# A change to a kernel

A Trainium2 kernel in raw Bass. Each change is traced through the code before it is run; then its result is given, and at the end why.

## The inputs

From the reference program:

~~~python
kernel_name = 'mk_adaln_d1_jaxref_r2_8c51b6'
~~~

The reference program's inputs, by name, type and shape:

~~~text
L0_attn_x: float32 [1, 8192, 512]
L0_attn_A: float32 [512, 16, 16]
L0_attn_Bm: float32 [512, 16]
L0_attn_Cm: float32 [512, 16]
L0_attn_Dm: float32 [512]
L0_attn_ln_w: float32 [512]
L0_attn_ln_b: float32 [512]
L0_attn_W_out: float32 [512, 512]
L0_attn_b_out: float32 [512]
L0_ffn_Win: float32 [512, 64]
L0_ffn_bin_: float32 [64]
L0_ffn_W1: float32 [64, 16]
L0_ffn_b1: float32 [64, 16]
L0_ffn_W2: float32 [64, 16]
L0_ffn_b2: float32 [64]
L0_ffn_Wout: float32 [64, 512]
L0_ffn_bout: float32 [512]
L0_c: float32 [1, 512]
L0_wmod: float32 [512, 3072]
~~~

## The kernel

This version passes the check below. Parts that the changes do not touch are left out, as marked.

~~~python
import numpy as np
import concourse.bass as bass
from concourse import mybir
from contextlib import ExitStack
P = 128
D = 512
T = 8192
NS = 16
L = P
NC = T // L
GC = P // NS
NG = D // GC
HALVES = 2
HG = NG // HALVES
HD = D // HALVES
OCT = HG // 8
LEVELS = 7
PW = L
LW = L // 2
H0 = L - NC
SCANS = 6
STEPS = LEVELS * OCT
SSTEPS = SCANS * OCT
HSTEPS = STEPS + SSTEPS
QB = D // P
M = 64
INNER = 16
EPS = 1e-5
TPS = 4
NT = NC // TPS
TPU = 2
NU = NC // TPU
UW = TPU * P
XS = 11
XF = 7
FP = 2
LAG = 6
BR = 32
RELU_RING = 4
XR = 14
XC = 6
CB = 8
NB = NC // CB
MOD_STEP = 8
TR = 4
AHEAD = 2
LNB = 4
KS = 16
LNA = 8
BDR = 4
BW = 4 * NS
QD = range(0, P, BW)
def adaln_ssm_kernel(nc, x_in, A_in, Bm_in, Cm_in, Dm_in, lnw_in, lnb_in, Wo_in, bo_in,
# ... lines 54 to 56 left out
    ALU = mybir.AluOpType
    ACT = mybir.ActivationFunctionType
    AX = mybir.AxisListType
    kscr = nc.dram_tensor("kernel_taps", [D, 2 * L], f32, kind="Internal").ap()
# ... lines 61 to 63 left out
    with ctx:
        def sb(name, shape, dt=f32):
            return ctx.enter_context(nc.sbuf_tensor(name, shape, dt))
        def sem(name):
            return ctx.enter_context(nc.semaphore(name))
        XY = sb("XY", [P, NB, D // 2, CB, 2])
        def column(c):
            return XY[:, c // CB, :, c % CB, :]
        def rows_of(ap):
            return ap.rearrange("p (i a) -> p i a", a=2)
        def pair_of(i):
            return XY[:, :, i, :, :].rearrange("p b c a -> p b (c a)")
        def channel(d):
            return XY[:, :, d // 2, :, d % 2]
        def flat_block(b):
            return XY[:, b, :, :, :].rearrange("p i c a -> p (i c a)")
        A0 = sb("arenaA", [P, 8736])
        PV = A0[:, 0:HG * 144].rearrange("p (g w) -> p g w", w=144)
        WP = A0[:, 4608:4608 + HG * 129].rearrange("p (g w) -> p g w", w=129)
        C0 = sb("arenaC", [P, 8192])
        BDs = C0[:, 0:2048].rearrange("p (r g m) -> p r g m", r=BDR, g=8)
        BDTs = C0[:, 2048:4096].rearrange("p (r g m) -> p r g m", r=BDR, g=8)
        UR = C0[:, 4096:5120]
        ROWS = sb("ROWS", [P, 4, D])
        ident = sb("ident", [P, P])
        bcs = sb("bcs", [P, 256])
        mask8 = sb("mask8", [P, GC])
        par = sb("par", [P, 2])
        par4 = sb("par4", [P, 4])
        ST = sb("ST", [P, 3, NC])
        ccol = sb("ccol", [P, QB])
        DmT = sb("DmT", [P, QB])
# ... lines 96 to 98 left out
        half_neg = sb("half_neg", [P, 8])
        CA1, SA, GA, GB = (ROWS[:, i, :] for i in range(4))
        mean_x, rstd_x, nmr_x = (ST[:, i, :] for i in range(3))
        wm = [flat_block(4 + i // 2)[:, (i % 2) * 2048:(i % 2 + 1) * 2048].rearrange("p (k n) -> p k n", k=QB) for i in range(6)]
        crep = GB.rearrange("p (k m) -> p k m", k=4)
        bcn = bcs[:, 0:128]
        CST = bcs[:, 0:128]
        BCT = bcs[:, 128:256]
        CM = UR.rearrange("p (g c) -> p g c", c=4 * GC)
        Uring = C0[:, 5120:6144].rearrange("p (r w) -> p r w", r=2)
        ktz = C0[:, 6144:6656].rearrange("p (b w) -> p b w", b=2)
        BDH = UR.rearrange("p (r h c) -> p r h c", r=4, h=4)
        Tring = [C0[:, c:c + GC * L].rearrange("p (h i) -> p h i", h=GC) for c in (5120, 6144, 7168, 1024)]
        xst = [C0[:, 5120 + r * D:5120 + (r + 1) * D] for r in range(XC)]
        xst += [flat_block(NB - 1)[:, r * D:(r + 1) * D] for r in range(XR - XC)]
        def slot(c):
            return c % XR if c < NC - 2 else c - (NC - 2)
        def turn(c):
            return 16 * (c // XR + 1) if c < NC - 2 else 16 * ((NC - 3) // XR + 2)
        ktu = C0[:, 6656:6912].rearrange("p (b w) -> p b w", b=2)
# ... lines 119 to 143 left out
        SB = b1f[:, 128:192]
        casa = sb("casa", [P, 2 * QB])
# ... lines 146 to 156 left out
        PS = ctx.enter_context(nc.psum_tensor("PS", [P, 8, 512], f32))
        def pv_ps(r):
            return PS[:, 2 * r:2 * r + 2, :].rearrange("p b (s w) -> p (b s) w", w=128)
        def w_ps(r):
            return PS[:, 4 + r, :].rearrange("p (g w) -> p g w", w=64)
        S = {}
        for name in ("consts", "ident_r", "ld_c", "ld_bc", "ld_A", "ld_small", "silu_r", "crep_r", "mod_mm", "mod_ev",
                     "bct_mm", "bct_ev", "par_r", "pad_r", "v0_r", "w0_r",
                     "bn_r", "rst_r", "xh_r", "dchain", "pchain", "em_r", "pick_r", "cst_mm", "cst_ev", "parca_r", "suf_r",
                     "ksa_r", "ktt_mm", "ktt_ev", "yb_mm", "yb_ev", "sv_r",
                     "bdp_r", "bdt_r", "lvl_mm", "lvl_ev", "scan_h", "cm_r", "kz_r", "tz_r", "k_mm", "w128_mm", "w128_ev", "kt_r", "k_saved",
                     "ut_mm", "ut_ev", "u_mm", "u_ev", "bdh_r", "o_mm", "t_mm", "y_ev", "bz_r",
                     "ld_wo", "wo_tr", "wo_ev", "ld_w", "prep_r", "prep_mm",
                     "ty_mm", "gelu_r", "o1_mm", "x2_r", "yst", "yr_r", "yh_r", "x2st", "x2rs", "xh2_r", "tx_mm", "xT_r",
                     "s_mm", "relu_r", "ffn_r", "o2_mm", "x3_r", "xres_r"):
            S[name] = sem(name)
        ld_wm = [sem(f"ld_wm{j}") for j in range(6)]
        x_ld = [sem(f"x_ld{r}") for r in range(XR)]
        t_ld = [sem(f"t_ld{r}") for r in range(TR)]
        xc_ld = [sem(f"xc_ld{r}") for r in range(XS)]
        x_st = [sem(f"x_st{r}") for r in range(XS)]
        MOD_ORDER = [1, 0, 4, 3, 2, 5]
        H_A, H_B = range(INNER // 2), range(INNER // 2, INNER)
        def tiles_of(n):
            return range(NC * n // STEPS, NC * (n + 1) // STEPS)
        block = ctx.enter_context(nc.Block())
        @block.sync
        def _(sp):
            with nc.allow_non_contiguous_dma(reason="columns of a few hundred elements"):
                sp.dma_start(ccol[:, :], c_in[0].rearrange("(k p) -> p k", p=P)).then_inc(S["ld_c"], 16)
                sp.dma_start(bcn[0:64, :], Bm_in.rearrange("(g c) n -> g (c n)", c=GC)).then_inc(S["ld_bc"], 16)
                sp.dma_start(bcn[64:128, :], Cm_in.rearrange("(g c) n -> g (c n)", c=GC)).then_inc(S["ld_bc"], 16)
                wv = wmod_in.rearrange("(k p) n -> p k n", p=P)
            Av = A_in.rearrange("(g c) n m -> (c n) g m", c=GC)
            def load_A(half):
                sp.dma_start(PV[:, :, PW:PW + NS], Av[:, half * HG:(half + 1) * HG, :]).then_inc(S["ld_A"], 16)
            load_A(0)
            with nc.allow_non_contiguous_dma(reason="columns of a few hundred elements"):
                sp.dma_start(DmT[:, :], Dm_in.rearrange("(k p) -> p k", p=P)).then_inc(S["ld_small"], 16)
                sp.dma_start(lnwb[:, 0:QB], lnw_in.rearrange("(k p) -> p k", p=P)).then_inc(S["ld_small"], 16)
                sp.dma_start(lnwb[:, QB:], lnb_in.rearrange("(k p) -> p k", p=P)).then_inc(S["ld_small"], 16)
            def load_x(c):
                if c >= XR:
                    sp.wait_ge(S["xh_r"], (c - XR if c < NC - 2 else NC - 8 + slot(c)) + 1)
                sp.dma_start(xst[slot(c)], x_t[:, c, :]).then_inc(x_ld[slot(c)], 16)
            for c in range(NC):
                load_x(c)
                if c >= XR - 1 and (c - XR + 1) % 3 == 0 and (c - XR + 1) // 3 < 6:
                    i = (c - XR + 1) // 3
                    j = MOD_ORDER[i]
                    sp.dma_start(wm[i], wv[:, :, j * D:(j + 1) * D]).then_inc(ld_wm[j], 16)
            def load_last_weights(g):
                with nc.allow_non_contiguous_dma(reason="columns of a few hundred elements"):
                    if g == 20:
                        sp.wait_ge(S["o_mm"], 2 * (NG - HG // 2))
                        sp.dma_start(WoN, Wo_in.rearrange("(o p) d -> p o d", p=P)).then_inc(S["ld_wo"], 16)
                    if g == 4:
                        sp.dma_start(WinS[:, :, :], Win_in.rearrange("(q p) m -> p q m", p=P)).then_inc(S["ld_w"], 16)
                    if g in (5, 6):
                        rows = slice(64 * (g - 5), 64 * (g - 4))
                        for dst, src in ((W1c, W1_in), (b1c, b1_in), (W2c, W2_in)):
                            sp.dma_start(dst[rows, :], src).then_inc(S["ld_w"], 16)
                    if g in (7, 8):
                        rows = slice(64 * (g - 7), 64 * (g - 6))
                        sp.dma_start(b2c[rows, :], b2_in.rearrange("(m a) -> m a", a=1)).then_inc(S["ld_w"], 16)
                        sp.dma_start(binc[rows, :], bin_in.rearrange("(m a) -> m a", a=1)).then_inc(S["ld_w"], 16)
                    if g == 11:
                        sp.wait_ge(S["lvl_mm"], HALVES * HSTEPS)
                        sp.dma_start(b1row, bo_in.partition_broadcast(P)).then_inc(S["ld_w"], 16)
                        sp.dma_start(b2row, bout_in.partition_broadcast(P)).then_inc(S["ld_w"], 16)
# ... lines 227 to 229 left out
            for half in range(HALVES):
                sp.wait_ge(S["kt_r"], 2 * (half + 1))
                sp.dma_start(kscr[half * HD:(half + 1) * HD, :].rearrange("(b p) w -> p b w", p=P), ktz).then_inc(S["k_saved"], 16)
                sp.wait_ge(S["k_saved"], KS * (half + 1))
                sp.wait_ge(S["u_mm"], 8 * (half + 1))
                sp.wait_ge(S["tz_r"], 2 * half + 1)
                for g in range(HG):
                    n = half * HG + g
                    if n >= TR:
                        sp.wait_ge(S["t_mm"], n - TR + 1)
                    if g == TR - 1:
                        sp.wait_ge(S["tz_r"], 2 * (half + 1))
                    row = (half * HG + g) * GC
                    upper = bass.AP(kscr.tensor, row * 2 * L, [[1, M], [2 * L, GC], [1, L]])
# ... lines 244 to 246 left out
                    if half == 0 and g == 2 * TR:
                        sp.wait_ge(S["lvl_ev"], HSTEPS)
                        sp.wait_ge(S["bdp_r"], HSTEPS)
                        load_A(1)
                    if half == HALVES - 1:
# ... lines 252 to 254 left out
            def load_unit(u):
                sp.dma_start(xr[u % XS], x_t[:, u * TPU:(u + 1) * TPU, :]).then_inc(xc_ld[u % XS], 16)
# ... lines 257 to 272 left out
        def _(gp):
            nch = [0]
            def chain(ins):
                nch[0] += 1
                ins.then_inc(S["pchain"], 1)
                gp.wait_ge(S["pchain"], nch[0])
# ... lines 279 to 290 left out
            def rstd_of(var, mean, rstd, nmr, w, done):
                chain(gp.tensor_scalar(rstd, var, EPS, 0.0, ALU.add, ALU.add))
                chain(gp.tensor_tensor(rstd, rstd, half_neg[:, 0:w], ALU.pow))
                chain(gp.tensor_tensor(nmr, mean, rstd, ALU.mult))
                gp.tensor_scalar(nmr, nmr, -1.0, 0.0, ALU.mult, ALU.add).then_inc(done, 1)
# ... lines 296 to 309 left out
            for half in range(HALVES):
# ... lines 311 to 346 left out
                for i in range(OCT, SSTEPS):
                    power_blocks(half, STEPS + i)
                    if i == SSTEPS // 2:
# ... lines 350 to 354 left out
                        ins.then_inc(S["tz_r"], 1)
                gp.wait_ge(S["bdt_r"], (half + 1) * HSTEPS)
                gp.memset(Tring[TR - 1][:, :, M:L], 0.0).then_inc(S["tz_r"], 1)
                for g in range(HG):
                    n = half * HG + g
                    if g % 8 == 0:
                        gp.wait_ge(S["scan_h"], half * SSTEPS + SSTEPS - OCT + g // 8 + 1)
                    if g >= 4:
                        gp.wait_ge(S["o_mm"], 4 * ((n - 4) // 2 + 1))
                    gp.tensor_tensor(BDH[:, g % 4, :, 1:NC], PV[:, g, H0:H0 + NC - 1].unsqueeze(1).to_broadcast([P, 4, NC - 1]),
                                     par4[:, :].unsqueeze(2).to_broadcast([P, 4, NC - 1]), ALU.mult).then_inc(S["bdh_r"], 1)
                    if half == 0 and g == HG - 6:
                        for i in range(AHEAD):
                            power_blocks(1, i)
            def rstd_y(v):
                gp.wait_ge(S["yst"], v + 1)
                if v >= 2:
                    gp.wait_ge(S["yh_r"], TPS * (v - 1))
                rstd_of(mvy[:, :, 1], mvy[:, :, 0], sy[:, v % 2, 0, :], sy[:, v % 2, 1, :], TPS, S["yr_r"])
            def residual(u):
                gp.wait_ge(xc_ld[u % XS], 16 * (u // XS + 1))
                for t in range(TPU):
                    c = TPU * u + t
                    chain(gp.tensor_scalar(tmp, xr[u % XS][:, t, :], rstd_x[:, c:c + 1], nmr_x[:, c:c + 1], ALU.mult, ALU.add))
                    chain(gp.tensor_tensor(tmp, tmp, Grow, ALU.mult))
                    gp.tensor_tensor(xr[u % XS][:, t, :], xr[u % XS][:, t, :], tmp, ALU.add).then_inc(S["xres_r"], 1)
                    gp.wait_ge(S["xres_r"], c + 1)
            gp.wait_ge(S["prep_r"], 2)
# ... lines 383 to 397 left out
        def _(act):
            act.wait_ge(S["ld_c"], 16)
            act.activation(ccol[:, :], ccol[:, :], ACT.Silu).then_inc(S["silu_r"], 1)
            act.wait_ge(S["bct_mm"], 1)
            act.activation(BCT, PS[:, 7, 0:128], ACT.Copy).then_inc(S["bct_ev"], 1)
            act.wait_ge(S["bct_ev"], 1)
            def normalise_x(c):
                act.wait_ge(S["rst_r"], c // LNB + 1)
                if c % CB == 0 and 4 <= c // CB < 7:
                    act.wait_ge(S["mod_mm"], 2 * (c // CB - 3))
                if c == NC - CB:
                    act.wait_ge(S["xh_r"], NC - CB)
                act.activation(column(c), rows_of(xst[slot(c)]), ACT.Identity, scale=rstd_x[:, c:c + 1],
                               bias=nmr_x[:, c:c + 1]).then_inc(S["xh_r"], 1)
            for half in range(HALVES):
                base = half * HSTEPS
                if half:
                    act.wait_ge(S["scan_h"], half * SSTEPS)
                act.activation(PV[:, :, PW - 1], BCT[:, half * HG:(half + 1) * HG], ACT.Copy).then_inc(S["v0_r"], 1)
                act.activation(WP[:, :, L], BCT[:, 64 + half * HG:64 + (half + 1) * HG], ACT.Copy).then_inc(S["v0_r"], 1)
                for c in tiles_of(0) if half == 0 else ():
                    normalise_x(c)
                for n in range(STEPS):
                    if half == 0 and n + 1 < STEPS:
                        for c in tiles_of(n + 1):
                            normalise_x(c)
                    k, o, r, w = n // OCT, n % OCT, (base + n) % 2, 2 ** (n // OCT)
                    if half == 0 and n == STEPS - 4:
                        act.wait_ge(S["cst_mm"], 1)
                        act.activation(CST, PS[:, 6, 0:128], ACT.Copy).then_inc(S["cst_ev"], 1)
                    if half and n == 0:
                        act.wait_ge(S["o_mm"], 2 * half * HG)
                        act.wait_ge(S["bdh_r"], half * HG)
                    act.wait_ge(S["lvl_mm"], base + n + 1)
                    act.activation(PV[:, 8 * o:8 * o + 8, PW:PW + NS], pv_ps(r)[:, :, LW:LW + NS], ACT.Copy)
                    act.activation(PV[:, 8 * o:8 * o + 8, PW - 2 * w:PW - w], pv_ps(r)[:, :, LW - w:LW], ACT.Copy)
                    act.activation(WP[:, 8 * o:8 * o + 8, L + 1 - 2 * w:L + 1 - w], w_ps(r)[:, :, LW - w:LW], ACT.Copy).then_inc(S["lvl_ev"], 1)
                act.wait_ge(S["w128_mm"], half + 1)
                act.activation(WP[:, :, 0], PS[:, 5, 0:HG], ACT.Copy).then_inc(S["w128_ev"], 1)
                for q in range(8):
                    n = 8 * half + q
                    act.wait_ge(S["ut_mm"], n + 1)
                    if q >= 2:
                        act.wait_ge(S["u_mm"], n - 1)
                    elif half:
                        act.wait_ge(S["t_mm"], half * HG)
                    act.activation(Uring[:, q % 2, :], PS[:, 6 + q % 2, :], ACT.Copy).then_inc(S["ut_ev"], 1)
                    if q == 5:
                        act.wait_ge(S["ktt_mm"], half + 1)
                        act.activation(kts, PS[:, 4, HD:2 * HD], ACT.Copy).then_inc(S["ktt_ev"], 1)
                act.wait_ge(S["yb_mm"], half + 1)
                act.wait_ge(S["sv_r"], half + 1)
                act.activation(PV[:, :, 0:GC], PS[:, 5, HD:2 * HD].rearrange("p (g h) -> p g h", h=GC), ACT.Copy).then_inc(S["yb_ev"], 1)
                for i in range(SSTEPS):
                    k, o, n = i // OCT, i % OCT, base + STEPS + i
                    r = n % 2
                    act.wait_ge(S["lvl_mm"], n + 1)
                    act.activation(PV[:, 8 * o:8 * o + 8, PW:PW + NS], pv_ps(r)[:, :, NC:NC + NS], ACT.Copy).then_inc(S["lvl_ev"], 1)
            def yhat(u):
                v = u * TPU // TPS
                act.wait_ge(S["yr_r"], v + 1)
                if u >= 1:
                    act.wait_ge(S["ty_mm"], 2 * u)
                for t in range(TPU):
                    i = (u * TPU + t) % TPS
                    act.activation(rows_of(hatY[:, t, :]), column(u * TPU + t), ACT.Identity, scale=sy[:, v % 2, 0, i:i + 1],
                                   bias=sy[:, v % 2, 1, i:i + 1]).then_inc(S["yh_r"], 1)
            def gelu(u, b):
                if u >= 2 and b == 0:
                    act.wait_ge(S["o1_mm"], TPU * (u - 1))
                act.wait_ge(S["ty_mm"], 2 * u + b + 1)
                for q in (2 * b, 2 * b + 1):
                    act.activation(zT[:, u % 2, q, :].rearrange("p (t i) -> p t i", i=P),
                                   PS[:, b, (q % 2) * UW:(q % 2 + 1) * UW].rearrange("p (t i) -> p t i", i=P)[:, :, ::-1],
                                   ACT.Gelu, scale=lnwb[:, q:q + 1], bias=lnwb[:, QB + q:QB + q + 1]).then_inc(S["gelu_r"], 1)
            def xhat2(u):
                act.wait_ge(S["x2rs"], u + 1)
                if u >= 1:
                    act.wait_ge(S["tx_mm"], 2 * u)
                for t in range(TPU):
                    act.activation(hatX[:, t, :], xr[u % XS][:, t, :], ACT.Identity, scale=s2[:, u % 2, 0, t:t + 1],
                                   bias=s2[:, u % 2, 1, t:t + 1]).then_inc(S["xh2_r"], 1)
            def x2_columns(u):
                if u >= 2:
                    act.wait_ge(S["s_mm"], u - 1)
                for b in range(2):
                    act.wait_ge(S["tx_mm"], 2 * u + b + 1)
                    act.activation(x2T[:, u % 2, 2 * b:2 * b + 2, :].rearrange("p q t -> p (q t)"), PS[:, b, :],
                                   ACT.Copy).then_inc(S["xT_r"], 1)
            def relus(p, hs):
                act.wait_ge(S["s_mm"], FP * (p + 1))
                for h in hs:
                    n = INNER * p + h
                    if n >= RELU_RING:
                        act.wait_ge(S["ffn_r"], n - RELU_RING + 1)
                    act.activation(rr[:, h % RELU_RING, :], PS[:, 5, 0:FP * P], ACT.Relu, scale=W1c[:, h:h + 1],
                                   bias=b1c[:, h:h + 1]).then_inc(S["relu_r"], 1)
            act.wait_ge(S["ld_small"], 48)
            act.wait_ge(S["prep_r"], 2)
            yhat(0)
# ... lines 498 to 516 left out
        def _(dve):
            nch = [0]
            def chain(ins):
                nch[0] += 1
                ins.then_inc(S["dchain"], 1)
                dve.wait_ge(S["dchain"], nch[0])
            dve.memset(WP[:, :, L + 1 - LW:L], 0.0).then_inc(S["pad_r"], 1)
            dve.wait_ge(S["silu_r"], 1)
            dve.tensor_copy(crep, ccol[:, :].unsqueeze(2).to_broadcast([P, QB, P])).then_inc(S["crep_r"], 1)
            dve.wait_ge(S["consts"], 3)
            for e in range(2):
                dve.reduce_sum(par[:, e:e + 1], mask8[:, e::2], AX.X).then_inc(S["par_r"], 1)
            for e in range(4):
                dve.reduce_sum(par4[:, e:e + 1], mask8[:, e::4], AX.X).then_inc(S["par_r"], 1)
            dve.wait_ge(S["par_r"], 6)
            dve.reduce_sum(em[:, 0:GC], ident[:, :].rearrange("p (j c) -> p c j", c=GC), AX.X).then_inc(S["em_r"], 1)
            dve.reduce_sum(em[:, GC:], ident[:, :].rearrange("p (j c) -> p j c", c=GC), AX.X).then_inc(S["em_r"], 1)
            dve.wait_ge(S["em_r"], 2)
            dve.tensor_copy(spread.rearrange("p (c n) -> p c n", n=NS), em[:, 0:GC].unsqueeze(2).to_broadcast([P, GC, NS])).then_inc(S["pick_r"], 1)
            def mod_rows(which):
                for i in which:
# ... lines 538 to 540 left out
                    if j in (1, 0):
                        row, col = (CA1, casa[:, 0:QB]) if j == 1 else (SA, casa[:, QB:])
                        chain(dve.tensor_scalar(row, src, 1.0 if j == 1 else 0.0, None, ALU.add))
                        chain(dve.tensor_tensor(GA.rearrange("p (q m) -> p q m", q=QB), row.rearrange("p (q m) -> p q m", q=QB),
                                                ident[:, :].unsqueeze(1).to_broadcast([P, QB, P]), ALU.mult))
                        dve.reduce_sum(col, GA.rearrange("p (q m) -> p q m", q=QB), AX.X).then_inc(S["mod_ev"], 1)
                        dve.wait_ge(S["mod_ev"], i + 1)
                    elif j in (2, 5):
# ... lines 549 to 557 left out
                        diag = GA.rearrange("p (q m) -> p q m", q=QB)
                        chain(dve.tensor_tensor(diag, src.rearrange("p (q m) -> p q m", q=QB),
                                                ident[:, :].unsqueeze(1).to_broadcast([P, QB, P]), ALU.mult))
                        ins = dve.reduce_sum(dst, diag, AX.X)
                        if j == 4:
                            chain(ins)
                            ins = dve.tensor_scalar(dst, dst, 1.0, None, ALU.add)
                        ins.then_inc(S["mod_ev"], 1)
                        dve.wait_ge(S["mod_ev"], i + 1)
            def stats_x(c):
                dve.wait_ge(x_ld[slot(c)], turn(c))
                if c >= 4:
                    dve.wait_ge(S["bn_r"], c - 3)
                chain(dve.bn_stats(bs6[:, c % 4, :], xst[slot(c)]))
                dve.bn_aggr(ST[:, 0:2, c], bs6[:, c % 4, :]).then_inc(S["bn_r"], 1)
            def power_mats(half, n):
                step = half * HSTEPS + n
                if step >= BDR:
                    dve.wait_ge(S["lvl_mm"], step - BDR + 1)
                dve.wait_ge(S["bdp_r"], step + 1)
                dve.transpose(BDTs[:, step % BDR, :, :], BDs[:, step % BDR, :, :]).then_inc(S["bdt_r"], 1)
            def y_out(n, g):
                dve.wait_ge(S["t_mm"], n + 1)
                if g == 0:
                    dve.wait_ge(S["yb_ev"], n // HG + 1)
                i = n * GC // 2
                for a in range(2):
                    dst = XY[:, :, i:i + GC // 2, :, a].rearrange("p b i c -> p i b c")
                    src = PS[:, g % 4, :].rearrange("p (i a b c) -> p a i b c", a=2, b=NB, c=CB)[:, a, :, :, :]
                    row = PV[:, g, a:GC:2].unsqueeze(2).unsqueeze(3).to_broadcast([P, GC // 2, NB, CB])
                    ins = dve.tensor_tensor(dst, src, row, ALU.add)
                ins.then_inc(S["y_ev"], 1)
            def split_row(row, dst, k):
                up = PS[:, 7, :]
                if k < 2:
                    chain(dve.tensor_copy(part, row))
                    chain(dve.tensor_copy(up, part))
                    chain(dve.scalar_tensor_tensor(out=row, in0=up, scalar=em[:, k:k + 1], in1=row, op0=ALU.mult, op1=ALU.add))
                else:
                    chain(dve.tensor_scalar(dst, row, em[:, 2:3], None, ALU.mult))
# ... lines 598 to 619 left out
                if g == 25:
                    chain(dve.tensor_tensor(WoutS, WoutN, GB, ALU.mult))
                if 26 <= g < 29:
                    split_row(b1row, bias1[:, :], g - 26)
                if 29 <= g < 32:
                    split_row(b2row, bias2, g - 29)
                if g == HG - 1:
                    dve.memset(bs6[:, 0, 0:1], 0.0).then_inc(S["prep_r"], 2)
                    dve.wait_ge(S["prep_r"], 2)
            for half in range(HALVES):
                base = half * HSTEPS
                for n in range(STEPS):
                    if n == 0 and half == 0:
                        for c in range(LNA):
                            stats_x(c)
                    if half == 0 or n >= AHEAD:
                        power_mats(half, n)
                    if half == 0:
                        for c in tiles_of(n):
                            if c + LNA < NC:
                                stats_x(c + LNA)
                        if n >= MOD_STEP + 1 and (n - MOD_STEP - 1) % 2 == 0 and (n - MOD_STEP - 1) // 2 < 6:
                            mod_rows([(n - MOD_STEP - 1) // 2])
                        if n == MOD_STEP + 12:
                            dve.tensor_tensor(picked.rearrange("p (s j) -> p s j", j=NS), casa[:, :].unsqueeze(2).to_broadcast([P, 2 * QB, NS]),
                                              em[:, GC:].unsqueeze(1).to_broadcast([P, 2 * QB, NS]), ALU.mult).then_inc(S["pick_r"], 1)
                for i in range(OCT):
                    power_mats(half, STEPS + i)
                if half == 0:
                    dve.wait_ge(S["cst_ev"], 1)
                    for a in range(2):
                        dve.tensor_scalar(parca[:, a, :], CST[:, 0:NG], par[:, a:a + 1], None, ALU.mult).then_inc(S["parca_r"], 1)
                dve.wait_ge(S["lvl_ev"], base + STEPS)
                sums = SB[:, half * HG:(half + 1) * HG]
                for o in range(OCT):
                    ins = dve.reduce_sum(sums[:, 8 * o:8 * o + 8], PV[:, 8 * o:8 * o + 8, 0:L], AX.X)
                chain(ins)
                dve.tensor_tensor(sums, sums, CST[:, NG + half * HG:NG + (half + 1) * HG], ALU.mult).then_inc(S["sv_r"], 1)
                dve.wait_ge(S["k_mm"], half + 1)
                dve.wait_ge(S["kz_r"], half + 1)
                if half == 0:
                    dve.wait_ge(S["ld_small"], 48)
                chain(dve.tensor_copy(ktu, PS[:, 4, 0:HD].rearrange("p (b w) -> p b w", b=2)))
                chain(dve.tensor_tensor(ktu[:, :, L - 1], ktu[:, :, L - 1], DmT[:, 2 * half:2 * half + 2], ALU.add))
                for b in range(2):
                    dve.tensor_scalar(ktz[:, b, 0:L], ktu[:, b, :], casa[:, 2 * half + b:2 * half + b + 1], None, ALU.mult).then_inc(S["kt_r"], 1)
                for b in range(2):
                    dve.tensor_scalar(ktsa[:, b, :], ktu[:, b, :], casa[:, QB + 2 * half + b:QB + 2 * half + b + 1], None,
                                      ALU.mult).then_inc(S["ksa_r"], 1)
                dve.wait_ge(S["parca_r"], 2)
                dve.wait_ge(S["sv_r"], half + 1)
                for q in range(8):
                    n = 8 * half + q
# ... lines 673 to 685 left out
                dve.wait_ge(S["u_ev"], 8 * (half + 1))
                for i in range(SSTEPS):
                    k, o, n = i // OCT, i % OCT, base + STEPS + i
                    if OCT <= i + 2 < SSTEPS:
                        power_mats(half, STEPS + i + 2)
                    if i >= 1:
                        scan_add(dve, S, PV, pv_ps, half, base, i - 1, ALU)
                scan_add(dve, S, PV, pv_ps, half, base, SSTEPS - 1, ALU)
                for g in range(HG):
                    if half == 0 and g == HG - 4:
                        for i in range(AHEAD):
                            power_mats(1, i)
                    if half == HALVES - 1 and 25 <= g < 25 + QB:
                        q = g - 25
                        dve.wait_ge(S["wo_tr"], q + 1)
                        dve.tensor_tensor(WoT[:, q, :], PS[:, 4 + 2 * (q % 2), :], GA, ALU.mult).then_inc(S["wo_ev"], 1)
                    y_out(half * HG + g, g)
                    if half == HALVES - 1:
                        last_weights(g)
# ... lines 705 to 717 left out
            def first_residual(u, t):
# ... lines 719 to 721 left out
                dve.wait_ge(S["xres_r"], n + 1)
                dve.tensor_tensor(x2, x2, PS[:, 2 + t, :], ALU.add).then_inc(S["x2_r"], 1)
                dve.wait_ge(S["x2_r"], n + 1)
                if u >= 1:
# ... lines 726 to 753 left out
            def second_residual(u):
                for t in range(TPU):
                    n = TPU * u + t
                    x3 = xr[u % XS][:, t, :]
                    dve.wait_ge(S["o2_mm"], n + 1)
                    dve.wait_ge(S["xh2_r"], n + 1)
                    dve.tensor_tensor(x3, x3, PS[:, 6 + t, :], ALU.add).then_inc(S["x3_r"], 1)
            dve.wait_ge(S["y_ev"], NG)
            y_stats(0, range(TPS))
# ... lines 763 to 780 left out
        def _(pe):
            pe.wait_ge(S["ident_r"], 1)
            pe.wait_ge(S["ld_bc"], 32)
            pe.transpose(PS[:, 7, 0:128], bcn, ident[:, :]).then_inc(S["bct_mm"], 1)
            pe.wait_ge(S["crep_r"], 1)
            pe.wait_ge(S["bct_ev"], 1)
            def mod_row(i):
                j = MOD_ORDER[i]
                pe.wait_ge(ld_wm[j], 16)
                if i:
                    pe.wait_ge(S["mod_ev"], i)
                for k in range(QB):
                    mm = pe.matmul(PS[:, 6 + i % 2, :], crep[:, k, :], wm[i][:, k, :], start=(k == 0), stop=(k == QB - 1))
                mm.then_inc(S["mod_mm"], 1)
            for half in range(HALVES):
                base = half * HSTEPS
                pe.wait_ge(S["v0_r"], 2 * (half + 1))
                pe.wait_ge(S["pad_r"], 2)
                for n in range(STEPS):
                    if half and n < 2:
                        pe.wait_ge(S["y_ev"], half * HG - 2 * (1 - n))
                    o, r = n % OCT, (base + n) % 2
                    b = (base + n) % BDR
                    if half == 0 and n >= MOD_STEP and (n - MOD_STEP) % 2 == 0 and (n - MOD_STEP) // 2 < 6:
                        mod_row((n - MOD_STEP) // 2)
                    if half == 0 and n == STEPS - 6:
                        pe.wait_ge(S["pick_r"], 2)
                        pe.matmul(PS[:, 6, 0:128], spread, picked, start=True, stop=True).then_inc(S["cst_mm"], 1)
                    pe.wait_ge(S["bdt_r"], base + n + 1)
                    if base + n >= 2:
                        pe.wait_ge(S["lvl_ev"], base + n - 1)
                    for j in range(8):
                        g = 8 * o + j
# ... lines 814 to 816 left out
                        for e in QD:
                            mm = pe.matmul(w_ps(r)[e:e + BW, j, 0:LW], BDs[e:e + BW, b, j, :], WP[e:e + BW, g, L + 1 - LW:L + 1],
                                           start=True, stop=True)
                    mm.then_inc(S["lvl_mm"], 1)
                pe.wait_ge(S["lvl_ev"], base + STEPS)
                pe.wait_ge(S["cm_r"], 4 * (half + 1))
                for b in range(2):
                    for m in range(4):
                        for e in range(4):
                            g = (4 * b + e) * 4 + m
                            mm = pe.matmul(PS[32 * e:32 * e + 32, 4, b * P:(b + 1) * P], CM[:, g, :], PV[:, g, 0:L],
                                           start=(m == 0), stop=(m == 3))
                mm.then_inc(S["k_mm"], 1)
                pe.wait_ge(S["bdt_r"], base + STEPS + OCT)
                for g in range(HG):
                    for e in QD:
                        mm = pe.matmul(PS[e:e + BW, 5, g:g + 1], BDs[e:e + BW, (base + STEPS + g // 8) % BDR, g % 8, :],
                                       WP[e:e + BW, g, L:L + 1], start=True, stop=True)
                mm.then_inc(S["w128_mm"], 1)
                def input_mats(q):
                    n = 8 * half + q
                    if q >= 2:
                        pe.wait_ge(S["ut_ev"], n - 1)
                    for i in range(4):
                        mm = pe.transpose(PS[:, 6 + q % 2, i * P:(i + 1) * P], PV[:, 4 * q + i, 0:L], ident[:, :])
                    mm.then_inc(S["ut_mm"], 1)
                if half == 0:
                    pe.wait_ge(S["cst_ev"], 1)
                    pe.wait_ge(S["xh_r"], NC)
                input_mats(0)
                for q in range(8):
# ... lines 848 to 853 left out
                    for i in range(4):
                        for e in range(4):
                            d = (half * HG + 4 * q + i) * GC + 2 * e
                            mm = pe.matmul(PS[32 * e:32 * e + 32, q % 4, i * P:(i + 1) * P],
                                           Uring[:, q % 2, i * P + 32 * e:i * P + 32 * e + 32], pair_of(d // 2),
                                           start=True, stop=True)
                    mm.then_inc(S["u_mm"], 1)
                    if q == 4:
                        pe.wait_ge(S["ksa_r"], 2 * (half + 1))
                        for b in range(2):
                            mm = pe.transpose(PS[:, 4, HD + b * P:HD + (b + 1) * P], ktsa[:, b, :], ident[:, :])
                        mm.then_inc(S["ktt_mm"], 1)
                pe.wait_ge(S["ktt_ev"], half + 1)
                pe.wait_ge(S["suf_r"], 1)
                pe.matmul(PS[:, 5, HD:2 * HD], suffix, kts, start=True, stop=True).then_inc(S["yb_mm"], 1)
                pe.wait_ge(S["u_ev"], 8 * half + 6)
                for i in range(SSTEPS):
                    k, o, n = i // OCT, i % OCT, base + STEPS + i
                    pe.wait_ge(S["bdt_r"], n + 1)
                    if i == 1:
                        pe.wait_ge(S["u_ev"], 8 * (half + 1))
                    if i >= 2:
                        pe.wait_ge(S["scan_h"], half * SSTEPS + i - 1)
                    for j in range(8):
                        g = 8 * o + j
                        for e in QD:
                            mm = pe.matmul(pv_ps(n % 2)[e:e + BW, j, 0:NS + NC], BDTs[e:e + BW, n % BDR, j, :],
                                           PV[e:e + BW, g, H0:PW + NS], start=True, stop=True)
                    mm.then_inc(S["lvl_mm"], 1)
                pe.wait_ge(S["scan_h"], (half + 1) * SSTEPS)
                pe.wait_ge(S["w128_ev"], half + 1)
                for g in range(HG):
                    n = half * HG + g
                    if half == HALVES - 1 and 24 <= g < 24 + QB:
                        q = g - 24
                        pe.wait_ge(S["ld_wo"], 16)
                        if q >= 2:
                            pe.wait_ge(S["wo_ev"], q - 1)
                        for o in range(QB):
                            mm = pe.transpose(PS[:, 4 + 2 * (q % 2), o * P:(o + 1) * P], WoN[:, o, q * P:(q + 1) * P], ident[:, :])
                        mm.then_inc(S["wo_tr"], 1)
                    if half == HALVES - 1 and g == 18:
                        pe.wait_ge(S["ld_w"], 16 * 15)
                        for r in range(2):
                            for q in range(QB):
                                mm = pe.matmul(PS[64 * r:64 * r + 64, 5, 0:1], WinS[:, q, :], cbsb[:, 4 + q:5 + q], start=(q == 0), stop=(q == QB - 1))
                        mm.then_inc(S["prep_mm"], 1)
                    if g == 0:
                        pe.wait_ge(S["bz_r"], half + 1)
                        pe.wait_ge(S["tz_r"], 2 * (half + 1))
                    if g % 2 == 0:
                        if g >= 4:
                            pe.wait_ge(S["y_ev"], n - 2)
                        pe.wait_ge(S["bdh_r"], n + 2)
                        for i in range(2):
                            if i:
                                pe.wait_ge(S["o_mm"], 2 * n + 2)
                            for e in range(2):
                                gi, ci = g + e, slice(256 * (i ^ e), 256 * (i ^ e) + 256)
                                ri = slice(BW * (i ^ e), BW * (i ^ e) + BW)
                                pe.matmul(PS[:, gi % 4, ci], WP[ri, gi, 0:L], BDH[ri, gi % 4, :, :], start=(i == 0), stop=False,
                                          skip_group_check=True).then_inc(S["o_mm"], 1)
                    pe.wait_ge(t_ld[n % TR], 32 * (n // TR + 1))
                    for h in range(GC):
                        for a in range(0, P, 64):
                            mm = pe.matmul(PS[a:a + 64, g % 4, h * NC:(h + 1) * NC], Tring[n % TR][:, h, a:a + 64], channel(n * GC + h),
                                           start=False, stop=(h == GC - 1), skip_group_check=True)
                    mm.then_inc(S["t_mm"], 1)
            pe.wait_ge(S["wo_ev"], QB)
            pe.wait_ge(S["y_ev"], NG)
            pe.wait_ge(S["prep_r"], 2)
            def t_y(u, b):
                pe.wait_ge(S["yh_r"], TPU * (u + 1))
                if u >= 3:
                    pe.wait_ge(S["xT_r"], 2 * (u - 3) + b + 1)
                elif u >= 1:
                    pe.wait_ge(S["gelu_r"], QB * (u - 1) + 2 * (b + 1))
                for q in (2 * b, 2 * b + 1):
                    for t in range(TPU):
                        i = (q % 2) * UW + t * P
                        mm = pe.transpose(PS[:, b, i:i + P], hatY[:, t, q * P:(q + 1) * P], ident[:, :])
                mm.then_inc(S["ty_mm"], 1)
            def out1(u, t, qs):
                n = TPU * u + t
                if t == 1 and qs[0] == 0 and u >= 1:
                    pe.wait_ge(S["x2_r"], n - TPU + 1)
                for q in qs:
                    if t == 0 and q % 2 == 0:
                        pe.wait_ge(S["gelu_r"], QB * u + q + 2)
                    mm = pe.matmul(PS[:, 2 + t, :], zT[:, u % 2, q, t * P:(t + 1) * P], WoT[:, q, :], start=(q == 0 and t == 1),
                                   stop=(q == QB - 1))
                if qs[-1] == QB - 1:
                    mm.then_inc(S["o1_mm"], 1)
            def bias_pair(u):
                if u >= 0:
                    pe.matmul(PS[:, 3, :], ones_bf[0:BR, :], bias1[0:BR, :], start=False, stop=False)
                if u + 1 < NU:
                    if u >= 0:
                        pe.wait_ge(S["x2_r"], TPU * u + 1)
                    pe.matmul(PS[:, 2, :], ones_bf[BR:2 * BR, :], bias1[BR:2 * BR, :], start=True, stop=False)
            def t_x(u, b):
                pe.wait_ge(S["xh2_r"], TPU * (u + 1))
                if u + 2 < NU:
                    pe.wait_ge(S["gelu_r"], QB * (u + 2) + 2 * (b + 1))
                else:
                    pe.wait_ge(S["xT_r"], 2 * (u - 1) + b + 1)
                for q in (2 * b, 2 * b + 1):
                    for t in range(TPU):
                        i = (q % 2) * UW + t * P
                        mm = pe.transpose(PS[:, b, i:i + P], hatX[:, t, q * P:(q + 1) * P], ident[:, :])
                mm.then_inc(S["tx_mm"], 1)
            def s_prod(u):
                pe.wait_ge(S["xT_r"], 2 * (u + 1))
                if u >= FP:
                    pe.wait_ge(S["relu_r"], INNER * (u // FP))
                for q in range(QB):
                    for t in range(TPU):
                        mm = pe.matmul(PS[M * t:M * t + M, 5, (u % FP) * P:(u % FP + 1) * P], WinS[:, q, :],
                                       x2T[:, u % 2, q, t * P:(t + 1) * P], start=(q == 0), stop=(q == QB - 1))
                mm.then_inc(S["s_mm"], 1)
            def out2(u):
                pe.wait_ge(S["ffn_r"], INNER * (u // FP + 1))
                if u >= 1:
                    pe.wait_ge(S["x3_r"], TPU * u)
                for t in range(TPU):
                    pe.matmul(PS[:, 6 + t, :], gS[M * t:M * t + M, (u // FP) % 2, (u % FP) * P:(u % FP + 1) * P],
                              WoutS[M * t:M * t + M, :], start=True, stop=False)
                for t in range(TPU):
                    r = BR * t
                    pe.matmul(PS[:, 6 + t, :], ones_bf[r:r + BR, :], bias2[r:r + BR, :], start=False, stop=True).then_inc(S["o2_mm"], 1)
# ... lines 984 to 1007 left out
def scan_add(dve, S, PV, pv_ps, half, base, i, ALU):
    k, o, n = i // OCT, i % OCT, base + STEPS + i
    w = 2 ** k
    dve.wait_ge(S["lvl_ev"], n + 1)
    st = PV[:, 8 * o:8 * o + 8, H0 + w:H0 + NC]
    dve.tensor_tensor(st, st, pv_ps(n % 2)[:, :, 0:NC - w], ALU.add).then_inc(S["scan_h"], 1)
_INS = ['L0_attn_x', 'L0_attn_A', 'L0_attn_Bm', 'L0_attn_Cm', 'L0_attn_Dm', 'L0_attn_ln_w', 'L0_attn_ln_b',
        'L0_attn_W_out', 'L0_attn_b_out', 'L0_ffn_Win', 'L0_ffn_bin_', 'L0_ffn_W1', 'L0_ffn_b1', 'L0_ffn_W2',
        'L0_ffn_b2', 'L0_ffn_Wout', 'L0_ffn_bout', 'L0_c', 'L0_wmod']
def kernel(**inputs):
# ... lines 1018 to 1023 left out
    for name in _INS:
        a = _np.ascontiguousarray(inputs[name])
        arrays[f"in_{name}"] = a
        args.append(nc.dram_tensor(f"in_{name}", a.shape, _mybir.dt.from_np(a.dtype), kind="ExternalInput").ap())
    res = nc.dram_tensor("out_0", (1, T, D), _mybir.dt.float32, kind="ExternalOutput").ap()
# ... lines 1029 to 1032 left out
~~~

## The check

Each version is built for the chip and then run in the instruction-level simulator with its race detector on. The run must end, and the outputs must be finite and agree with the reference within bounds. A version can fail by a data race, a semaphore race, a deadlock, NaN or inf, wrong values, a read of memory that it has not written, or a refusal by the build. The simulator fills memory that was never written with NaN and refuses most reads of bytes that still belong to an earlier tile.

## Change 1, to the kernel above

~~~diff
--- before.py
+++ after.py
@@ -105,6 +105,9 @@
         CST = bcs[:, 0:128]
         BCT = bcs[:, 128:256]
         CM = UR.rearrange("p (g c) -> p g c", c=4 * GC)
+        ones16, colm = C0[:, 3072:3200], C0[:, 3200:3216]
+        prod, mix = (C0[:, c:c + HG * NS].rearrange("p (g m) -> p g m", m=NS) for c in (3072, 3584))
+        Bk, Ck = (SA[:, 64 * i:64 * (i + 1)].rearrange("p (k n) -> p k n", n=NS) for i in range(2))
         Uring = C0[:, 5120:6144].rearrange("p (r w) -> p r w", r=2)
         ktz = C0[:, 6144:6656].rearrange("p (b w) -> p b w", b=2)
         BDH = UR.rearrange("p (r h c) -> p r h c", r=4, h=4)
@@ -164,7 +167,7 @@
                      "bct_mm", "bct_ev", "par_r", "pad_r", "v0_r", "w0_r",
                      "bn_r", "rst_r", "xh_r", "dchain", "pchain", "em_r", "pick_r", "cst_mm", "cst_ev", "parca_r", "suf_r",
                      "ksa_r", "ktt_mm", "ktt_ev", "yb_mm", "yb_ev", "sv_r",
-                     "bdp_r", "bdt_r", "lvl_mm", "lvl_ev", "scan_h", "cm_r", "kz_r", "tz_r", "k_mm", "w128_mm", "w128_ev", "kt_r", "k_saved",
+                     "bdp_r", "bdt_r", "lvl_mm", "lvl_ev", "scan_h", "cm_r", "kz_r", "tz_r", "k_mm", "ld_k0", "mix_r", "mix_mm", "kt_r", "k_saved",
                      "ut_mm", "ut_ev", "u_mm", "u_ev", "bdh_r", "o_mm", "t_mm", "y_ev", "bz_r",
                      "ld_wo", "wo_tr", "wo_ev", "ld_w", "prep_r", "prep_mm",
                      "ty_mm", "gelu_r", "o1_mm", "x2_r", "yst", "yr_r", "yh_r", "x2st", "x2rs", "xh2_r", "tx_mm", "xT_r",
@@ -201,6 +204,10 @@
                 sp.dma_start(xst[slot(c)], x_t[:, c, :]).then_inc(x_ld[slot(c)], 16)
             for c in range(NC):
                 load_x(c)
+                if c == XR - 1:
+                    with nc.allow_non_contiguous_dma(reason="columns of a few hundred elements"):
+                        for dst, src in ((Bk, Bm_in), (Ck, Cm_in)):
+                            sp.dma_start(dst, src.rearrange("(k p) n -> p k n", p=P)).then_inc(S["ld_k0"], 16)
                 if c >= XR - 1 and (c - XR + 1) % 3 == 0 and (c - XR + 1) // 3 < 6:
                     i = (c - XR + 1) // 3
                     j = MOD_ORDER[i]
@@ -412,8 +419,7 @@
             for half in range(HALVES):
                 base = half * HSTEPS
                 if half:
-                    act.wait_ge(S["scan_h"], half * SSTEPS)
-                act.activation(PV[:, :, PW - 1], BCT[:, half * HG:(half + 1) * HG], ACT.Copy).then_inc(S["v0_r"], 1)
+                    act.wait_ge(S["o_mm"], 2 * half * HG)
                 act.activation(WP[:, :, L], BCT[:, 64 + half * HG:64 + (half + 1) * HG], ACT.Copy).then_inc(S["v0_r"], 1)
                 for c in tiles_of(0) if half == 0 else ():
                     normalise_x(c)
@@ -432,8 +438,6 @@
                     act.activation(PV[:, 8 * o:8 * o + 8, PW:PW + NS], pv_ps(r)[:, :, LW:LW + NS], ACT.Copy)
                     act.activation(PV[:, 8 * o:8 * o + 8, PW - 2 * w:PW - w], pv_ps(r)[:, :, LW - w:LW], ACT.Copy)
                     act.activation(WP[:, 8 * o:8 * o + 8, L + 1 - 2 * w:L + 1 - w], w_ps(r)[:, :, LW - w:LW], ACT.Copy).then_inc(S["lvl_ev"], 1)
-                act.wait_ge(S["w128_mm"], half + 1)
-                act.activation(WP[:, :, 0], PS[:, 5, 0:HG], ACT.Copy).then_inc(S["w128_ev"], 1)
                 for q in range(8):
                     n = 8 * half + q
                     act.wait_ge(S["ut_mm"], n + 1)
@@ -564,6 +568,22 @@
                             ins = dve.tensor_scalar(dst, dst, 1.0, None, ALU.add)
                         ins.then_inc(S["mod_ev"], 1)
                         dve.wait_ge(S["mod_ev"], i + 1)
+            def first_mix(half):
+                chain(dve.tensor_copy(ones16.rearrange("p (c n) -> p c n", n=NS), mask8[:, :].unsqueeze(2).to_broadcast([P, GC, NS])))
+                chain(dve.reduce_sum(colm, ident[:, :].rearrange("p (c n) -> p n c", n=NS), AX.X))
+                dve.tensor_tensor(mix, BCT[:, half * HG:(half + 1) * HG].unsqueeze(2).to_broadcast([P, HG, NS]),
+                                  colm.unsqueeze(1).to_broadcast([P, HG, NS]), ALU.mult).then_inc(S["mix_r"], 1)
+            def first_column(half):
+                dve.wait_ge(S["ld_A"], 16 * (half + 1))
+                dve.wait_ge(S["mix_mm"], half + 1)
+                chain(dve.tensor_tensor(prod, PV[:, :, PW:PW + NS], PS[:, 6, :].rearrange("p (g m) -> p g m", m=NS), ALU.mult))
+                dve.reduce_sum(PV[:, :, PW - 1], prod, AX.X).then_inc(S["v0_r"], 1)
+            def first_tap():
+                dve.wait_ge(S["ld_k0"], 32)
+                dve.wait_ge(S["ld_small"], 48)
+                chain(dve.tensor_tensor(Bk, Bk, Ck, ALU.mult))
+                chain(dve.reduce_sum(casa[:, 0:QB], Bk, AX.X))
+                chain(dve.tensor_tensor(DmT[:, :], DmT[:, :], casa[:, 0:QB], ALU.add))
             def stats_x(c):
                 dve.wait_ge(x_ld[slot(c)], turn(c))
                 if c >= 4:
@@ -626,6 +646,8 @@
                 if g == HG - 1:
                     dve.memset(bs6[:, 0, 0:1], 0.0).then_inc(S["prep_r"], 2)
                     dve.wait_ge(S["prep_r"], 2)
+            dve.wait_ge(S["bct_ev"], 1)
+            first_mix(0)
             for half in range(HALVES):
                 base = half * HSTEPS
                 for n in range(STEPS):
@@ -634,6 +656,10 @@
                             stats_x(c)
                     if half == 0 or n >= AHEAD:
                         power_mats(half, n)
+                    if half == 0 and n == 0:
+                        first_column(0)
+                    if half == 0 and n == 6:
+                        first_tap()
                     if half == 0:
                         for c in tiles_of(n):
                             if c + LNA < NC:
@@ -660,7 +686,7 @@
                 if half == 0:
                     dve.wait_ge(S["ld_small"], 48)
                 chain(dve.tensor_copy(ktu, PS[:, 4, 0:HD].rearrange("p (b w) -> p b w", b=2)))
-                chain(dve.tensor_tensor(ktu[:, :, L - 1], ktu[:, :, L - 1], DmT[:, 2 * half:2 * half + 2], ALU.add))
+                chain(dve.tensor_copy(ktu[:, :, L - 1], DmT[:, 2 * half:2 * half + 2]))
                 for b in range(2):
                     dve.tensor_scalar(ktz[:, b, 0:L], ktu[:, b, :], casa[:, 2 * half + b:2 * half + b + 1], None, ALU.mult).then_inc(S["kt_r"], 1)
                 for b in range(2):
@@ -692,6 +718,10 @@
                         scan_add(dve, S, PV, pv_ps, half, base, i - 1, ALU)
                 scan_add(dve, S, PV, pv_ps, half, base, SSTEPS - 1, ALU)
                 for g in range(HG):
+                    if half == 0 and g == HG - 12:
+                        first_mix(1)
+                    if half == 0 and g == HG - 8:
+                        first_column(1)
                     if half == 0 and g == HG - 4:
                         for i in range(AHEAD):
                             power_mats(1, i)
@@ -792,6 +822,8 @@
                 for k in range(QB):
                     mm = pe.matmul(PS[:, 6 + i % 2, :], crep[:, k, :], wm[i][:, k, :], start=(k == 0), stop=(k == QB - 1))
                 mm.then_inc(S["mod_mm"], 1)
+            pe.wait_ge(S["mix_r"], 1)
+            pe.matmul(PS[:, 6, :], ones16, mix, start=True, stop=True).then_inc(S["mix_mm"], 1)
             for half in range(HALVES):
                 base = half * HSTEPS
                 pe.wait_ge(S["v0_r"], 2 * (half + 1))
@@ -824,15 +856,9 @@
                     for m in range(4):
                         for e in range(4):
                             g = (4 * b + e) * 4 + m
-                            mm = pe.matmul(PS[32 * e:32 * e + 32, 4, b * P:(b + 1) * P], CM[:, g, :], PV[:, g, 0:L],
+                            mm = pe.matmul(PS[32 * e:32 * e + 32, 4, b * P:(b + 1) * P], CM[:, g, :], PV[:, g, 1:L + 1],
                                            start=(m == 0), stop=(m == 3))
                 mm.then_inc(S["k_mm"], 1)
-                pe.wait_ge(S["bdt_r"], base + STEPS + OCT)
-                for g in range(HG):
-                    for e in QD:
-                        mm = pe.matmul(PS[e:e + BW, 5, g:g + 1], BDs[e:e + BW, (base + STEPS + g // 8) % BDR, g % 8, :],
-                                       WP[e:e + BW, g, L:L + 1], start=True, stop=True)
-                mm.then_inc(S["w128_mm"], 1)
                 def input_mats(q):
                     n = 8 * half + q
                     if q >= 2:
@@ -881,7 +907,6 @@
                                            PV[e:e + BW, g, H0:PW + NS], start=True, stop=True)
                     mm.then_inc(S["lvl_mm"], 1)
                 pe.wait_ge(S["scan_h"], (half + 1) * SSTEPS)
-                pe.wait_ge(S["w128_ev"], half + 1)
                 for g in range(HG):
                     n = half * HG + g
                     if half == HALVES - 1 and 24 <= g < 24 + QB:
@@ -898,6 +923,9 @@
                             for q in range(QB):
                                 mm = pe.matmul(PS[64 * r:64 * r + 64, 5, 0:1], WinS[:, q, :], cbsb[:, 4 + q:5 + q], start=(q == 0), stop=(q == QB - 1))
                         mm.then_inc(S["prep_mm"], 1)
+                    if half == 0 and g == HG - 10:
+                        pe.wait_ge(S["mix_r"], 2)
+                        pe.matmul(PS[:, 6, :], ones16, mix, start=True, stop=True).then_inc(S["mix_mm"], 1)
                     if g == 0:
                         pe.wait_ge(S["bz_r"], half + 1)
                         pe.wait_ge(S["tz_r"], 2 * (half + 1))
@@ -911,7 +939,7 @@
                             for e in range(2):
                                 gi, ci = g + e, slice(256 * (i ^ e), 256 * (i ^ e) + 256)
                                 ri = slice(BW * (i ^ e), BW * (i ^ e) + BW)
-                                pe.matmul(PS[:, gi % 4, ci], WP[ri, gi, 0:L], BDH[ri, gi % 4, :, :], start=(i == 0), stop=False,
+                                pe.matmul(PS[:, gi % 4, ci], WP[ri, gi, 1:L + 1], BDH[ri, gi % 4, :, :], start=(i == 0), stop=False,
                                           skip_group_check=True).then_inc(S["o_mm"], 1)
                     pe.wait_ge(t_ld[n % TR], 32 * (n // TR + 1))
                     for h in range(GC):
~~~

### Trace

1. Hunks in order.
 - Aliases: `ones16` C0[3072:3200], `colm` C0[3200:3216], `prod` C0[3072:3584], `mix` C0[3584:4096], and `Bk`, `Ck` in SA[0:128].
 - Semaphores `w128_mm`, `w128_ev` become `ld_k0`, `mix_r`, `mix_mm`.
 - Sync: two loads into Bk, Ck after `load_x(13)`.
 - ACT: half 1 waits `o_mm` 64 instead of `scan_h`. The PV column 127 write and the WP column 0 eviction go.
 - DVE: `first_mix`, `first_column`, `first_tap` defined. Calls sit before the loop, at n=0 and n=6 of half 0, and at g=20 and g=24 of half 0. Tap L-1 is copied from DmT.
 - PE: mix matmuls into bank 6 at the start and at g=22 of half 0. The K product reads PV 1:129, the w128 block goes, and the carry product reads WP 1:129.

2. Constants: GC=8, NG=64, HG=32, OCT=4, STEPS=28, SSTEPS=24, HSTEPS=52, H0=64, PW=L=128. `mix` is 32*16=512 columns, so the product fills exactly one bank. A 2-D output with a 3-D moving operand has the same element count, 512.

3. What does the mix matmul compute? `ones16[k,(c,n)]` is mask8[k,c], one where k belongs to channel block c. `colm[k,m]` sums ident over c, giving one where k%16==m. `mix[k,g,m]` is B[k,g] at k%16==m. The product `ones16.T @ mix` puts B of channel c, component m, on all 16 partitions of block c. PV[:, g, 128:144] holds A[n,m] on partition (c n). The product summed over m is therefore A·B. Column 127 now starts at AB, and after doubling column j holds A^(128-j)B.

4. Do all consumers follow that shift? The K product wanted A^(127-j)B at j, and PV column j+1 gives it for j=0..126. Output j=127 reads column 128, an A^128 entry, which is not tap 0. The line `chain(dve.tensor_copy(ktu[:, :, L - 1], DmT...))` replaces it after a chained copy, before ktz and ktsa read it. `first_tap` makes DmT = D + sum B*C in the same (k p) layout, so tap 0 is CB+D.

5. Carry: `input_mats` transposes PV 0:128, so chunk states become S'=A·S. `sums` uses the same columns, so the constant term shifts equally. The scan with A^128 is linear and unchanged. The old carry used WP column c = C A^(128-c) on S; the new one uses column c+1 = C A^(127-c) on A·S. Equal. The local Toeplitz taps are repaired in step 4, and ktsa with them.

6. WP column 0 is no longer written. Printed reads are 65:129 in the levels and 1:129 in the carry. The last level, w=64, writes 1:65; the first, w=1, writes 127; column 128 is from ACT. No unwritten byte is read.

7. Start order: the DVE waits `bct_ev` 1, chains ones16 and colm, and mix raises `mix_r` to 1. PE waits 1 after `crep_r`, writes bank 6, and raises `mix_mm` to 1. The DVE reaches `first_column(0)` after `power_mats(0,0)`, which needs only `bdp_r` 1 (`power_blocks` left out, unchanged). ACT adds one to `v0_r`, the DVE one; PE waits 2. Nothing in this ring waits on a later PE level. The eight stats before it wait on loads 0..7, which need no release.

8. Does `prod` overwrite ones16 while PE reads it? The DVE waits `mix_mm` first. BDTs slots are 512 wide from 2048: prod is slot 2, mix slot 3. Steps 0 and 1 use slots 0 and 1. The step 2 transpose writes slot 2 later on the DVE. The Trainium skill describes the vector queue as strict FIFO, and intervening chained stats complete behind the reduce. Slot 3's reader, PE, was waited for. Bank 6 is next written by `mod_row(0)` at n=8, behind `v0_r` 2.

9. Can ACT overwrite A in PV 128:144 before `first_column(0)` reads it? ACT waits `lvl_mm` 1, which PE reaches only after `v0_r` 2. Closed.

10. Bk/Ck: the DMAs are issued after load 13, before load 14's wait on `xh_r`. Two DMAs share `ld_k0`, but the wait is the full 32. SA is written by `mod_rows` for j=0 at n=11 (part left out), after n=6. casa[:,0:4] is scratch until j=1 at n=9 rewrites it. DmT's load is inside the 48 waited for. All three operations are chained.

11. Half 0 to half 1. `first_mix(1)` at g=20 writes slots 2 and 3, last read by PE in scan steps 50 and 51. `scan_add` waited `lvl_ev` 52, which follows `lvl_mm` 52. Tring's fourth slot starts at column 1024 and ends at 2048, outside the scratch. Transposes at g=28 are steps 52 and 53, slots 0 and 1. Step 54 is after the reduce.

12. Deadlock at g=22? PE waits `mix_r` 2; the DVE reaches g=20 after y_out(19), needing `t_mm` 20, already issued. At g=24 the DVE needs `mix_mm` 2 and `ld_A` 32; PE passes g=22, and `load_A(1)` is issued at sync g=8 after `lvl_ev` and `bdp_r` 52. PE at g=24 waits `y_ev` 22, available. No cycle.

13. Bank 6 at g=22: the last reader was ACT at q=6, whose Uring result the u products consume (their wait is in left-out lines, unchanged). y products use banks 0..3. Half 1 writes bank 6 first in `input_mats(0)`, behind `v0_r` 4. No collision.

14. Column 127 rewritten at g=24 while states are live: BDH reads PV 64:127, excluding 127. PE scan reads of 127 ended before `lvl_ev` 52. The DVE's own scan_adds precede it, with semaphore waits between. A was reloaded and waited for at 32. `v0_r` reaches 4 only with both half 1 writes.

15. WP column 128 is now read by the carry, so ACT's half 1 rewrite could race. Each pair adds 4 to `o_mm`, 16 pairs give 64, and `act.wait_ge(S["o_mm"], 2 * half * HG)` is that count. PE needs nothing further from ACT in that loop.

16. Removed w128 block: PE's wait on `bdt_r` base+32 also covered `mod_rows`. The last mod row is at DVE n=19, and `bdt_r` 28 from the levels still covers it. Bank 5 is free after `lvl_ev` base+28. The BDs readers removed only relax reuse. PE's K read of column 128 follows `lvl_ev` base+28, and the next ACT write there follows a later `lvl_mm`. No printed line names the old semaphores.

17. Weighing: the riskiest new access is the carry's read of WP column 128 against ACT's half 1 rewrite, closed by the `o_mm` 64 wait. Second is the scratch in BDTs slots 2 and 3, closed by `mix_mm` and `lvl_ev` 52. The algebra agrees everywhere followed. Residual doubt is in aliases among left-out lines. The forecast is a pass.

Verdict before the run: it passes the check (chance of passing: 88 in 100).

### Result

The version passed the check. It also gave the right result on a Trainium2 chip.

## Why change 1 passed

A near version failed with a data race:

~~~text
RaceCondition: Single-core race (core 0)
READ(arenaA) without proper synchronization with prior op WRITE(arenaA) which is Activation instruction #187, but this READ is only synchronized with Activation instructions through #186.
Prior Instruction I-2435 : ACT Activation wait:S[scan_h]>=24 out=[dt.float32@arenaA_set+4736:[[8736, 128], [129, 32]]] in=[dt.float32@bcs_set+224:[[256, 128], [1, 32]], 0, 1, 0] func=ActivationFunctionType.Copy  update:S[v0_r]++1
[cut]
~~~

From that version to this one:

~~~diff
--- before.py
+++ after.py
@@ -420,5 +420,5 @@
                 base = half * HSTEPS
                 if half:
-                    act.wait_ge(S["scan_h"], half * SSTEPS)
+                    act.wait_ge(S["o_mm"], 2 * half * HG)
                 act.activation(WP[:, :, L], BCT[:, 64 + half * HG:64 + (half + 1) * HG], ACT.Copy).then_inc(S["v0_r"], 1)
                 for c in tiles_of(0) if half == 0 else ():
~~~

The change is sound because the shift by one power of A is applied consistently. PV column 127 starts at AB, so the carried states become A·S, and the carry product reads `WP[ri, gi, 1:L + 1]` to compensate. Tap 0 comes from `DmT`.

The easiest place to break is WP column 128. Previously the carry read only `0:L`, and ACT's half 1 rewrite of that column was kept off the last reader, the removed w128 product, by `act.wait_ge(S["w128_mm"], half + 1)`, earlier on ACT. Now the half 0 carries read column 128, and PE begins them only after `scan_h` reaches 24. A rewrite gated on the same 24 is therefore unordered with them.

The near version shows this. Its message names the ACT write at arenaA+4736, which is 4608+128, with step 129 and count 32, behind `wait:S[scan_h]>=24`. The reader is not named; it is likely the PE carry matmul.

The passing line `act.wait_ge(S["o_mm"], 2 * half * HG)` waits for 64. The half 0 carries raise `o_mm` by 4 for each of 16 pairs, so all have completed by then. The deciding rule, that a cross-engine overwrite must wait for the last read, comes from the code and the message. The skill page on PSUM adds that increments attached to the matmul fire at completion.

The trace in hindsight. The forecast was right. Step 15 decided it: it names the half 1 rewrite of WP column 128 against the carry and counts 16 pairs times 4 as 64, exactly the wait that the near version lacks. Steps 7, 10, 13 and 16 leaned partly on left-out lines (`power_blocks`, parts of `mod_rows`, the waits before the u products), and step 5 on the unseen use of `sums`. The pass settles the doubt about aliases among left-out lines for the simulated run, and the separate chip run gave the right result. The scratch reuse in step 11 was closed by `lvl_ev` 52, not by a run that removed it.

To carry over. When a read window moves by one column, find who rewrites the newly included column for the next pass. Check that this writer waits on the count of completed reads, not on the event that lets those reads begin.
